# A change to a kernel

A Trainium2 kernel in raw Bass. Each change is traced through the code before it is run; then its result is given, and at the end why.

## The inputs

From the reference program:

~~~python
kernel_name = 'mk_prb_d1_jaxref_r4_c3cc49'
_drawn_inputs = setup_inputs
def setup_inputs(seed: int=0):
    np.random.seed(seed)
    _w = jnp.asarray
    def _L0_attn_setup():
        import jax, jax.numpy as jnp
        import numpy as np
        N_HEAD = 16
        N_EMBED = 512
        N_BLOCK = 512
        THETA = 10000.0
        def _rope_cos_sin(n_head, head_dim):
            freqs = THETA ** (-(jnp.arange(0, head_dim, 2, dtype=jnp.float32) / head_dim))
            t = jnp.arange(n_head, dtype=jnp.float32)
            ang = jnp.outer(t, freqs)
            return (jnp.cos(ang)[None, :, None, :], jnp.sin(ang)[None, :, None, :])
        def _apply_rope(x, cos, sin):
            B, H, T, hd = x.shape
            xp = x.reshape(B, H, T, hd // 2, 2)
            a, b = (xp[..., 0], xp[..., 1])
            out = jnp.stack([a * cos - b * sin, a * sin + b * cos], axis=-1)
            return out.reshape(B, H, T, hd)
        key = jax.random.key(seed)
        ks = jax.random.split(key, 5)
        E = N_EMBED
        x = jax.random.normal(ks[0], (2, 512, E), dtype=jnp.float32)
        s = 1.0 / np.sqrt(E)
        w_attn = jax.random.normal(ks[1], (E, 3 * E), dtype=jnp.float32) * s
        b_attn = jnp.zeros((3 * E,), dtype=jnp.float32)
        w_proj = jax.random.normal(ks[2], (E, E), dtype=jnp.float32) * s
        b_proj = jnp.zeros((E,), dtype=jnp.float32)
        return {'x': x, 'w_attn': w_attn, 'b_attn': b_attn, 'w_proj': w_proj, 'b_proj': b_proj}
    _L0_attn_in = _L0_attn_setup()
    def _L0_ffn_setup():
        import jax, jax.numpy as jnp
        import numpy as np
        TOP_K = 2
        key = jax.random.key(seed)
        k1, k2, k3, k4 = jax.random.split(key, 4)
        B, S, H, I, E = (2, 256, 512, 352, 8)
        hidden_states = jax.random.normal(k1, (B, S, H), dtype=jnp.float32)
        gate_w = jax.random.normal(k2, (E, H), dtype=jnp.float32) * (1.0 / np.sqrt(H))
        w1 = jax.random.normal(k3, (E, 2 * I, H), dtype=jnp.float32) * (1.0 / np.sqrt(H))
        w2 = jax.random.normal(k4, (E, H, I), dtype=jnp.float32) * (1.0 / np.sqrt(I))
        return {'hidden_states': hidden_states, 'gate_w': gate_w, 'w1': w1, 'w2': w2}
    _L0_ffn_in = _L0_ffn_setup()
    _d = {'L0_attn_x': _L0_attn_in['x'], 'L0_attn_w_attn': _L0_attn_in['w_attn'], 'L0_attn_b_attn': _L0_attn_in['b_attn'], 'L0_attn_w_proj': _L0_attn_in['w_proj'], 'L0_attn_b_proj': _L0_attn_in['b_proj'], 'L0_ffn_gate_w': _L0_ffn_in['gate_w'], 'L0_ffn_w1': _L0_ffn_in['w1'], 'L0_ffn_w2': _L0_ffn_in['w2']}
    _x0 = _d['L0_attn_x']
    _d['L0_attn_x'] = jax.random.normal(jax.random.fold_in(jax.random.key(seed), 1), (2, 1024, 512), dtype=_x0.dtype)
    del _x0
    return _d
def setup_inputs(seed=0):
    import zlib
    import numpy as np
    out = dict(_drawn_inputs(seed))
    spreads = {'L0_attn_b_attn': (0.0, 0.8), 'L0_attn_b_proj': (0.0, 0.1)}
    factors = {}
    for name, (base, spread) in spreads.items():
        noise = np.random.default_rng([zlib.crc32(name.encode()), seed]).standard_normal(out[name].shape)
        drawn = base * np.exp(spread * noise) if base else spread * noise
        out[name] = jnp.asarray(drawn.astype(out[name].dtype))
    for name, factor in factors.items():
        out[name] = (out[name] * factor).astype(out[name].dtype)
    return out
~~~

## The kernel

This version passes the check below. Parts that the changes do not touch are left out, as marked.

~~~python
import concourse.bass as bass
from concourse import mybir
from contextlib import ExitStack
F32 = mybir.dt.float32
F32R = mybir.dt.float32r
BF16 = mybir.dt.bfloat16
U32 = mybir.dt.uint32
I32 = mybir.dt.int32
ALU = mybir.AluOpType
ACT = mybir.ActivationFunctionType
AX = mybir.AxisListType
P = 128
B, S, D = 2, 1024, 512
T = B * S
H, HD = 16, 32
DK = D // P
CH = 512
NCH = T // CH
TPC = CH // P
NT = T // P
E, I, TOPK = 8, 352, 2
HG = P // HD
NG = H // HG
QK_TILES = 2 * NG
# ... lines 25 to 29 left out
def as_f32(ap):
    return ap.bitcast(F32)
class Memory:
    def __init__(self, nc, ctx):
        self.nc, self.ctx = nc, ctx
    def sbuf(self, name, shape, dtype):
        return self.ctx.enter_context(self.nc.sbuf_tensor(name, shape, dtype))
    def psum(self, name, shape, dtype=F32):
        return self.ctx.enter_context(self.nc.psum_tensor(name, shape, dtype))
    def sem(self, name):
        return self.ctx.enter_context(self.nc.semaphore(name))
def project_qkv(nc, keep, scratch, x, w_attn, bias_qk, bias_qk_pair, bias_v, gate_t, rope_cos, rope_sin,
                rope_cos_col, rope_sin_col):
    ctx = ExitStack()
    with ctx:
# ... lines 45 to 50 left out
        turned = m.sbuf("turned", [P, DK, D], F32)
# ... lines 52 to 73 left out
        xn = m.sbuf("xn", [P, TPC, D], F32)
        ident, logits = m.sbuf("ident", [P, P], F32), keep["logits"]
        RING = 6
        banks = [m.psum(f"bank{i}", [P, CH]) for i in range(RING)]
        USES = DK + 1 + TPC + QK_TILES + 1
# ... lines 79 to 93 left out
        pool_chain = m.sem("pool_chain")
# ... lines 95 to 116 left out
        def _(sp):
# ... lines 118 to 124 left out
            with sp.Fori(0, NCH) as c:
                sp.wait_ge(xn_done, (c + 1) * TPC)
                sp.dma_start(xn_view[bass.ds(c, 1)].rearrange("c p a d -> (c p) a d"), xn[:]).then_inc(xn_stored, 16)
                for a in range(TPC):
                    sp.wait_ge(v_ready, c * TPC + (a + 1))
                    sp.dma_start(v_view[:, bass.ds(c * TPC + a, 1), :], st_v[:, a:a + 1, :]).then_inc(v_free[a], 16)
                for i in range(QK_TILES):
                    sp.wait_ge(st_ready, c * QK_TILES + (i + 1))
                    sp.dma_start(qk_hi_view[i, :, bass.ds(c * CH, CH)], as_f32(st_hi[:, i % STG, :])).then_inc(st_free[i % STG], 16)
                    sp.dma_start(qk_lo_view[i, :, bass.ds(c * CH, CH)], as_f32(st_lo[:, i % STG, :])).then_inc(st_free[i % STG], 16)
# ... lines 135 to 141 left out
        def _(pool):
            nc.gpsimd.memset(ident[:], 0.0).then_inc(pool_chain, 1)
            pool.wait_ge(pool_chain, 1)
# ... lines 145 to 150 left out
            for i, (lo, hi) in enumerate(parts[1:]):
                w = w_raw[:, :, lo:hi]
                pair = w.rearrange("p k (n two) -> p k n two", two=2)
# ... lines 154 to 159 left out
                last.then_inc(pool_chain, 1)
                done += 1
                pool.wait_ge(pool_chain, done)
                for k in range(DK):
                    last = nc.gpsimd.tensor_tensor(w[:, k, :], w[:, k, :], cos_row[:], ALU.mult)
                last.then_inc(pool_chain, 1)
                done += 1
                pool.wait_ge(pool_chain, done)
                nc.gpsimd.tensor_tensor(w, w, turned[:], ALU.add).then_inc(pool_chain, 1)
                done += 1
                pool.wait_ge(pool_chain, done)
                nc.gpsimd.tensor_copy(w_hi[:, :, lo:hi], w).then_inc(pool_chain, 1)
                done += 1
                pool.wait_ge(pool_chain, done)
                nc.gpsimd.tensor_tensor(w_lo[:, :, lo:hi], w, as_f32(w_hi[:, :, lo:hi]), ALU.subtract).then_inc(wqk_done, 1)
            for c in range(1, NCH):
                pool.wait_ge(rstd_done, 2)
                pool.wait_ge(bank_full, (c - 1) * USES + DK)
                pool.wait_ge(xn_stored, c * 16)
                for a in range(TPC):
                    t = c * TPC + a
                    nc.gpsimd.tensor_scalar(xn[:, a, :], x_raw[:, t, :], mean_var[:, t, 0:1], rstd[:, t:t + 1],
                                            ALU.subtract, ALU.mult).then_inc(xn_done, 1)
        @block.scalar
        def _(act):
# ... lines 185 to 192 left out
            for i in (1, 0, 2):
                lo, hi = parts[i]
                act.dma_start(w_raw[:, :, lo:hi], w_view[:, :, lo:hi]).then_inc(w_in[i], 16)
# ... lines 196 to 199 left out
            nc.scalar.copy(gate_hi[:], gate_raw[:]).then_inc(whi_done, 1)
# ... lines 201 to 210 left out
            nc.scalar.copy(w_hi[:, :, 2 * D:3 * D], w_raw[:, :, 2 * D:3 * D]).then_inc(whi_done, 1)
            act.wait_ge(bias_done, 1)
            with act.Fori(0, NCH) as c:
                for k in range(DK):
                    act.wait_ge(bank_full, c * USES + (k + 1))
                    nc.scalar.copy(xt_hi[:, k, :], banks[k % RING][:]).then_inc(hi_done, 1)
                for i in range(QK_TILES):
                    u = U_QK + i
                    act.wait_ge(bank_full, c * USES + (u + 1))
# ... lines 220 to 223 left out
        def _(dve):
            n = [0]
            def link(ins):
                n[0] += 1
                ins.then_inc(chain, 1)
                dve.wait_ge(chain, n[0])
            def invert(lo, hi, number):
                r, v, t = rstd[:, lo:hi], mean_var[:, lo:hi, 1], newton[:, lo:hi]
                dve.wait_ge(root_done, number)
# ... lines 233 to 237 left out
                dve.wait_ge(rstd_done, number)
# ... lines 239 to 255 left out
            nc.vector.tensor_tensor(gate_lo[:], gate_raw[:], as_f32(gate_hi[:]), ALU.subtract).then_inc(wlo_done, 1)
            dve.wait_ge(whi_done, 2)
            nc.vector.tensor_tensor(w_lo[:, :, 2 * D:3 * D], w_raw[:, :, 2 * D:3 * D], as_f32(w_hi[:, :, 2 * D:3 * D]),
                                    ALU.subtract).then_inc(wlo_done, 1)
# ... lines 260 to 264 left out
            with dve.Fori(0, NCH) as c:
                HI = DK + QK_TILES
                for k in range(DK):
                    dve.wait_ge(hi_done, c * HI + (k + 1))
                    nc.vector.tensor_tensor(xt_lo[:, k, :], banks[k % RING][:], as_f32(xt_hi[:, k, :]),
                                            ALU.subtract).then_inc(bank_free, 1)
                u = U_GATE
                dve.wait_ge(bank_full, c * USES + (u + 1))
                nc.vector.tensor_copy(logits_t[0:E, :], banks[u % RING][0:E, :]).then_inc(bank_free, 1)
                for a in range(TPC):
                    u = U_V + a
                    dve.wait_ge(bank_full, c * USES + (u + 1))
                    dve.wait_ge(v_free[a], (c + 1) * 16)
                    nc.vector.tensor_tensor(st_v[:, a, :], banks[u % RING][:], bias_v_row[:], ALU.add).then_inc(v_ready, 1)
                for i in range(QK_TILES):
                    u = U_QK + i
                    dve.wait_ge(hi_done, c * HI + (DK + i + 1))
                    nc.vector.scalar_tensor_tensor(st_lo[:, i % STG, :], banks[u % RING][:], bias_rot[:, i:i + 1],
                                                   as_f32(st_hi[:, i % STG, :]), ALU.add, ALU.subtract).then_inc(st_ready, 1)
                u = U_LT
                dve.wait_ge(bank_full, c * USES + (u + 1))
                nc.vector.tensor_copy(logits[:, bass.ds(c * TPC, TPC), :],
                                      banks[u % RING][:].rearrange("p (a q) -> p a q", q=P)[:, :, 0:E]).then_inc(bank_free, 1)
        @block.tensor
        def _(pe):
# ... lines 290 to 292 left out
            def claim(c, u):
                if u >= RING:
                    sem, per, number = reads[u - RING]
                    pe.wait_ge(sem, c * per + number + (sem is bank_free))
                else:
                    pe.wait_ge(bank_free, c * (DK + 2) + 1)
# ... lines 299 to 306 left out
            with pe.Fori(0, NCH) as c:
# ... lines 308 to 324 left out
                for i in range(QK_TILES):
                    u = U_QK + i
                    if i % NG == 0:
                        pe.wait_ge(wqk_done, i // NG + 1)
# ... lines 329 to 338 left out
def route(nc, keep, scratch):
    ctx = ExitStack()
    with ctx:
# ... lines 342 to 346 left out
        before = m.sbuf("before", [P, P], BF16)
# ... lines 348 to 364 left out
        place = m.sbuf("place", [P, NT, E], F32)
# ... lines 366 to 371 left out
        consts, pool_chain = m.sem("consts_r"), m.sem("pool_chain_r")
        chain, shift_done, exp_done = m.sem("chain_r"), m.sem("shift_done_r"), m.sem("exp_done_r")
# ... lines 374 to 376 left out
        def _(pool):
            nc.gpsimd.iota(iota_e[:], pattern=[[1, E]], base=0, channel_multiplier=0,
                           allow_small_or_imprecise_dtypes=True).then_inc(consts, 1)
            nc.gpsimd.iota(iota_rows[:], pattern=[[P, NT]], base=0, channel_multiplier=0,
                           allow_small_or_imprecise_dtypes=True).then_inc(consts, 1)
            nc.gpsimd.iota(iota_tile[:], pattern=[[1, SLOT_TILES]], base=0, channel_multiplier=0,
                           allow_small_or_imprecise_dtypes=True).then_inc(consts, 1)
            pool.wait_ge(consts, 3)
            nc.gpsimd.memset(ones[:], 1.0).then_inc(consts, 1)
            nc.gpsimd.memset(before[:], 0.0).then_inc(pool_chain, 1)
            pool.wait_ge(pool_chain, 1)
            nc.gpsimd.affine_select(out=before[:], in_=before[:], compare_op=ALU.is_ge, fill=1.0, base=0,
                                    pattern=[[-1, P]], channel_multiplier=1).then_inc(consts, 1)
        @block.scalar
        def _(act):
            act.wait_ge(shift_done, 1)
            nc.scalar.activation(expd[:], shifted[:], ACT.Exp).then_inc(exp_done, 1)
        @block.tensor
        def _(pe):
            pe.wait_ge(consts, 5)
            pe.wait_ge(both_done, 1)
            rows = both[:].rearrange("p a e -> p (a e)")
            nc.tensor.matmul(rank_ps[:, 0:NT * E], before[:], rows, start=True, stop=True).then_inc(counted, 1)
            nc.tensor.matmul(total_ps[:, 0:NT * E], ones[:], rows, start=True, stop=True).then_inc(counted, 1)
        @block.vector
        def _(dve):
            n = [0]
            def link(ins):
                n[0] += 1
                ins.then_inc(chain, 1)
# ... lines 407 to 411 left out
            V.tensor_tensor(shifted[:], logits[:], per_tile(top1[:]), ALU.subtract).then_inc(shift_done, 1)
            dve.wait_ge(exp_done, 1)
# ... lines 414 to 423 left out
            dve.wait_ge(consts, 5)
# ... lines 425 to 452 left out
            V.tensor_copy(keep["slot"][:], slot_f[:])
# ... lines 454 to 458 left out
def experts(nc, keep, scratch, x, w_proj, b_proj, w1_t, w2_t):
    ctx = ExitStack()
    with ctx:
# ... lines 462 to 467 left out
        ident = m.sbuf("ident3", [P, P], F32)
        RES = 4
        res = m.sbuf("res", [P, RES, D], F32)
        rows = m.sbuf("rows", [P, 2, D], F32)
# ... lines 472 to 478 left out
        down = [m.psum(f"down{r}", [P, CH]) for r in range(2)]
        ident_done, pool_chain = m.sem("ident3_done"), m.sem("pool_chain3")
# ... lines 481 to 484 left out
        biased, proj_full, res_done = m.sem("biased"), m.sem("proj_full"), m.sem("res_done")
        rows_in = [m.sem(f"rows_in{r}") for r in range(2)]
        y_out = [m.sem(f"y_out{r}") for r in range(2)]
        turned, turned_read = m.sem("rows_turned"), m.sem("rows_t_done")
# ... lines 489 to 491 left out
        x_rows = x.rearrange("b (a p) d -> (b a) p d", p=P)
        res_rows = scratch["res"].rearrange("(a p) d -> a p d", p=P)
        in_rows = scratch["routed"].rearrange("(a p) d -> a p d", p=P)
        y_rows = scratch["y"].rearrange("(a p) d -> a p d", p=P)
        block = ctx.enter_context(nc.Block())
        def run_tiles(engine, tile):
            for i in range(4):
                tile(i, i % 2, i // 2)
            with engine.Fori(2, (SLOT_TILES - 1) // 2) as pairs:
# ... lines 501 to 503 left out
        def past(i, least):
            return not isinstance(i, int) or i >= least
        def early(i):
            return isinstance(i, int) and i < 2
        @block.sync
        def _(sp):
            sp.dma_start(wp[:], w_proj.rearrange("(g p) d -> p g d", p=P)).then_inc(wp_in, 16)
            for a in range(NT + 2):
                if a < NT:
# ... lines 513 to 515 left out
                    sp.dma_start(res[:, r, :], x_rows[a]).then_inc(res_in[r], 16)
                if a >= 2:
                    sp.wait_ge(res_done, a - 1)
                    sp.dma_start(res_rows[a - 2], res[:, (a - 2) % RES, :]).then_inc(res_out[(a - 2) % RES], 16)
            def tile(i, r, half):
                if not early(i):
                    sp.wait_ge(turned, i - 1)
                sp.dma_start(rows[:, r:r + 1, :], in_rows[bass.ds(i, 1)].rearrange("a p d -> p a d")).then_inc(rows_in[r], 16)
# ... lines 524 to 527 left out
        def _(pool):
            nc.gpsimd.memset(ident[:], 0.0).then_inc(pool_chain, 1)
            pool.wait_ge(pool_chain, 1)
            nc.gpsimd.affine_select(out=ident[:], in_=ident[:], compare_op=ALU.not_equal, fill=1.0, base=0,
                                    pattern=[[-1, P]], channel_multiplier=1).then_inc(ident_done, 1)
            pool.wait_ge(bp_in, 16)
            for a in range(NT):
                pool.wait_ge(res_in[a % RES], 16 * (a // RES + 1))
                nc.gpsimd.tensor_tensor(res[:, a % RES, :], res[:, a % RES, :], bp[:], ALU.add).then_inc(biased, 1)
            for e in range(E):
                pool.wait_ge(weights_in[e], 3 * 16)
                pool.sem_inc(expert_ready, 1)
            def tile(i, r, half):
                pool.wait_ge(y_read, i + 1)
                pool.dma_start(y_rows[bass.ds(i, 1)].rearrange("a p d -> p a d"), y[:, r:r + 1, :]).then_inc(y_out[r], 16)
            run_tiles(pool, tile)
            pool.wait_ge(y_out[0], 16 * ((SLOT_TILES + 1) // 2))
            pool.wait_ge(y_out[1], 16 * (SLOT_TILES // 2))
        @block.scalar
        def _(act):
# ... lines 548 to 554 stand in the diff
            def rows_to_sbuf(i, r):
                act.wait_ge(turned, i + 1)
                if not early(i):
                    act.wait_ge(gu_full, 2 * (i - 1))
                nc.scalar.copy(rows_t[r][:], turn_ps[:]).then_inc(turned_read, 1)
            def y_to_sbuf(i, r, half):
                act.wait_ge(y_full, i + 1)
                if not early(i):
                    act.wait_ge(y_out[r], half * 16)
                nc.scalar.copy(y[:, r, :], down[r][:]).then_inc(y_read, 1)
            def tile(i, r, half):
                if past(i, 2):
                    y_to_sbuf(i - 2, r, half - 1)
                act.wait_ge(gu_full, i * 2 + 1)
                if past(i, 1):
                    act.wait_ge(hidden_done, i)
                nc.scalar.activation(gated[:], gu[r][0][:, 0:I], ACT.Silu).then_inc(silu_done, 1)
                if not (isinstance(i, int) and i == SLOT_TILES - 1):
# ... lines 573 to 578 left out
        def _(dve):
            for a in range(NT):
                dve.wait_ge(proj_full, a + 1)
                dve.wait_ge(biased, a + 1)
                nc.vector.tensor_tensor(res[:, a % RES, :], gu[a % 2][0][:], res[:, a % RES, :], ALU.add).then_inc(res_done, 1)
# ... lines 584 to 589 left out
            def tile(i, r, half):
                if not (isinstance(i, int) and i == 0):
# ... lines 592 to 600 left out
        def _(pe):
            pe.wait_ge(wp_in, 16)
            for a in range(NT):
                if a >= 2:
                    pe.wait_ge(res_done, a - 1)
                for g in range(NG):
                    last = nc.tensor.matmul(gu[a % 2][0][:], o_t[:, g, a * P:(a + 1) * P], wp[:, g, :],
                                            start=(g == 0), stop=(g == NG - 1))
                last.then_inc(proj_full, 1)
            pe.wait_ge(ident_done, 1)
            pe.wait_ge(res_done, NT)
            def turn_rows(i, r, half):
                pe.wait_ge(rows_in[r], (half + 1) * 16)
                if not (isinstance(i, int) and i == 0):
                    pe.wait_ge(turned_read, i)
                for k in range(DK):
                    last = nc.tensor.transpose(turn_ps[:, k * P:(k + 1) * P], rows[:, r, k * P:(k + 1) * P], ident[:])
                last.then_inc(turned, 1)
            def up(i, r, e, j):
                for k in range(DK):
                    last = nc.tensor.matmul(gu[r][j][:, 0:I], rows_t[r][:, k * P:(k + 1) * P],
                                            w1[:, bass.ds(e, 1), k, j * I:(j + 1) * I].rearrange("p o n -> p (o n)"),
# ... lines 623 to 642 left out
            def tile(i, r, half):
                if past(i, 2):
                    before = expert_of(i - 2)
                e = expert_of(i)
                if past(i, 2):
                    down_product(i - 2, r, before)
# ... lines 649 to 655 left out
                if not (isinstance(i, int) and i == SLOT_TILES - 1):
# ... lines 657 to 663 left out
def combine(nc, keep, scratch, out):
    RINGS = 4
    ctx = ExitStack()
    with ctx:
        m = Memory(nc, ctx)
        first = m.sbuf("first", [P, RINGS, D], F32)
        second = m.sbuf("second", [P, RINGS, D], F32)
        total = m.sbuf("total_out", [P, RINGS, D], F32)
        weight, slot = keep["weight"], keep["slot"]
        got = [[m.sem(f"got{j}{r}") for r in range(RINGS)] for j in range(TOPK)]
# ... lines 674 to 676 left out
        res_rows = scratch["res"].rearrange("(a p) d -> a p d", p=P)
# ... lines 678 to 680 left out
        def _(pool):
            for a in range(NT):
# ... lines 683 to 685 left out
                for j, row in enumerate((first, second)):
                    pool.indirect_dma_start(out=row[:, r, :], out_offset=None, in_=scratch["y"],
                                            in_offset=bass.IndirectOffsetOnAxis(ap=slot[:, j, a:a + 1], axis=0)).then_inc(got[j][r], 16)
# ... lines 689 to 695 left out
                    sp.dma_start(total[:, r, :], res_rows[a]).then_inc(res_in[r], 16)
                if a >= 2:
                    sp.wait_ge(both_added, a - 1)
                    sp.dma_start(out_rows[a - 2], total[:, (a - 2) % RINGS, :]).then_inc(stored[(a - 2) % RINGS], 16)
            for s in stored:
                sp.wait_ge(s, 16 * NT // RINGS)
        @block.vector
        def _(dve):
            for a in range(NT):
                r, nth = a % RINGS, 16 * (a // RINGS + 1)
                dve.wait_ge(res_in[r], nth)
                dve.wait_ge(got[0][r], nth)
                nc.vector.scalar_tensor_tensor(total[:, r, :], first[:, r, :], weight[:, 0, a:a + 1], total[:, r, :],
                                               ALU.mult, ALU.add).then_inc(one_added, 1)
                dve.wait_ge(got[1][r], nth)
# ... lines 711 to 810 stand in the diff
            nc.gpsimd.affine_select(out=mask_m[:], in_=mask_m[:], compare_op=ALU.is_ge, fill=NEG, base=0,
                                    pattern=[[-1, P]], channel_multiplier=1).then_inc(consts, 1)
# ... lines 813 to 980 stand in the diff
        "qk_hi": nc.dram_tensor("qk_hi", [2 * D, T], F32).ap(),
        "qk_lo": nc.dram_tensor("qk_lo", [2 * D, T], F32).ap(),
        "v": nc.dram_tensor("v_all", [T, D], F32).ap(),
        "routed": nc.dram_tensor("routed", [SLOT_TILES * P, D], F32).ap(),
        "y": nc.dram_tensor("y_all", [SLOT_TILES * P, D], F32).ap(),
        "res": nc.dram_tensor("res_all", [T, D], F32).ap(),
        "xn": nc.dram_tensor("xn_all", [T, D], F32).ap(),
    }
    ctx = ExitStack()
    with ctx:
        m = Memory(nc, ctx)
        keep = {"logits": m.sbuf("logits", [P, NT, E], F32)}
        project_qkv(nc, keep, scratch, x, w_attn, bias_qk, bias_qk_pair, bias_v, gate_t, rope_cos, rope_sin,
                    rope_cos_col, rope_sin_col)
        keep["slot"] = m.sbuf("slot", [P, TOPK, NT], U32)
        keep["weight"] = m.sbuf("weight", [P, TOPK, NT], F32)
        keep["tile_expert"] = m.sbuf("tile_expert", [1, SLOT_TILES], I32)
        keep["o_t"] = m.sbuf("o_t", [P, NG, T], F32)
        route(nc, keep, scratch)
        attend(nc, keep, scratch)
        experts(nc, keep, scratch, x, w_proj, b_proj, w1_t, w2_t)
        combine(nc, keep, scratch, out)
def kernel(L0_attn_x, L0_attn_w_attn, L0_attn_b_attn, L0_attn_w_proj, L0_attn_b_proj, L0_ffn_gate_w, L0_ffn_w1, L0_ffn_w2):
# ... lines 1004 to 1006 left out
    half = HD // 2
    freqs = np.float32(10000.0) ** (-(np.arange(0, HD, 2, dtype=np.float32) / np.float32(HD)))
# ... lines 1009 to 1015 left out
    pair = b_qk.reshape(-1, 2)[:, ::-1].reshape(-1)
    laid_out = {
        "x": L0_attn_x, "w_attn": L0_attn_w_attn, "bias_qk": columns(b_qk), "bias_qk_pair": columns(pair),
# ... lines 1019 to 1029 left out
    args.append(nc.dram_tensor("out_0", (B, S, D), F32, kind="ExternalOutput").ap())
# ... lines 1031 to 1033 left out
~~~

## The check

Each version is built for the chip and then run in the instruction-level simulator with its race detector on. The run must end, and the outputs must be finite and agree with the reference within bounds. A version can fail by a data race, a semaphore race, a deadlock, NaN or inf, wrong values, a read of memory that it has not written, or a refusal by the build. The simulator fills memory that was never written with NaN and refuses most reads of bytes that still belong to an earlier tile.

## Change 1, to the kernel above

~~~diff
--- before.py
+++ after.py
@@ -548,7 +548,7 @@
             act.dma_start(bp[:], b_proj.partition_broadcast(P)).then_inc(bp_in, 16)
             for e in range(E):
                 if e:
-                    act.wait_ge(res_done, 2 * e)
+                    act.wait_ge(res_done, min(3 * e, NT))
                 act.dma_start(w1[:, e], w1_t[e].rearrange("(k p) n -> p k n", p=P)).then_inc(weights_in[e], 16)
                 act.dma_start(w2[:, e, 0:2, :], w2_t[e, 0:2 * P, :].rearrange("(k p) n -> p k n", p=P)).then_inc(weights_in[e], 16)
                 act.dma_start(w2[0:I - 2 * P, e, 2, :], w2_t[e, 2 * P:I, :]).then_inc(weights_in[e], 16)
@@ -711,100 +711,129 @@
                 dve.wait_ge(one_added, a + 1)
                 nc.vector.scalar_tensor_tensor(total[:, r, :], second[:, r, :], weight[:, 1, a:a + 1], total[:, r, :],
                                                ALU.mult, ALU.add).then_inc(both_added, 1)
-def attend(nc, keep, scratch, extra=None):
-    ROUNDS = B * NG
+def attend(nc, keep, scratch):
+    PAIR = 2
+    PAIRS = HG // PAIR
+    SETS = B * PAIRS
+    ROUNDS = NG * SETS
     TQ = S // P
+    NC = S // CH
     STACK = 3 * HD + 2
-    steps = [(c, pair, j) for c in range(S // CH) for pair in range(HG // 2) for j in range((c + 1) * TPC)]
+    steps = [(c, j) for c in range(NC) for j in range((c + 1) * TPC)]
     NS = len(steps)
-    units = [(h, i, c) for h in range(HG) for i in range(TQ) for c in range(i // TPC + 1)]
+    units = [(h, i, c) for h in range(PAIR) for i in range(TQ) for c in range(i // TPC + 1)]
     NU = len(units)
-    FIRST, PER = 5, 3
-    USES = NU + 2
-    TURN = FIRST + (NU + PER - 1) // PER
+    PER = NU // NS
+    RING = 3
+    TURN_STEP = 2
+    TURN_AT = TURN_STEP * PER
+    TURN_BANK = TURN_AT % RING
+    def place(u):
+        return u + (u >= TURN_AT)
+    def bank_at(at):
+        return 1 if at == NU else at % RING
+    def bank_before(at, turned):
+        back, bank = 0, bank_at(at)
+        while True:
+            at -= 1
+            if at < 0:
+                back, at = back + 1, NU
+            if bank_at(at) == bank and (turned or at != TURN_AT):
+                return back, at
     ctx = ExitStack()
     with ctx:
         m = Memory(nc, ctx)
-        q_st = [m.sbuf(f"q_stack{b}", [P, HG, S], F32R) for b in range(B)]
-        k_st = [m.sbuf(f"k_stack{b}", [P, HG, S], F32R) for b in range(B)]
-        v_st = [m.sbuf(f"v_ones{b}", [P, TQ, HG, 2 * HD], F32) for b in range(B)]
+        q_st = [m.sbuf(f"q_stack{i}", [P, PAIR, S], F32R) for i in range(SETS)]
+        k_st = [m.sbuf(f"k_stack{i}", [P, PAIR, S], F32R) for i in range(SETS)]
+        v_st = [m.sbuf(f"v_ones{i}", [P, TQ, PAIR, 2 * HD], F32) for i in range(SETS)]
         PR = 3
-        probs = m.sbuf("probs", [P, PR, 2, CH], F32)
-        o_raw = m.sbuf("o_raw", [P, 2, CH], F32)
-        sums = m.sbuf("sums", [P, 2, CH], F32)
-        inv = m.sbuf("inv", [P, 2, CH], F32)
-        mx = m.sbuf("mx", [P, HG, TQ], F32)
-        mx_far = m.sbuf("mx_far", [P, HG, TQ - TPC], F32)
-        row_hi = m.sbuf("row_hi", [HG * TQ, P], F32R)
-        row_lo = m.sbuf("row_lo", [HG * TQ, P], F32R)
+        probs = m.sbuf("probs", [P, PR, PAIR, CH], F32)
+        o_raw = m.sbuf("o_raw", [P, NC, CH], F32)
+        sums = m.sbuf("sums", [P, NC, CH], F32)
+        inv = m.sbuf("inv", [P, NC, CH], F32)
+        mx = [m.sbuf(f"mx{i}", [P, PAIR, TQ], F32) for i in range(2)]
+        mx_far = m.sbuf("mx_far", [P, PAIR, TQ - TPC], F32)
+        row_hi = m.sbuf("row_hi", [PAIR * TQ, P], F32R)
+        row_lo = m.sbuf("row_lo", [PAIR * TQ, P], F32R)
         ident = m.sbuf("ident2", [P, P], F32)
         ident16 = m.sbuf("ident16", [P, P], BF16)
         mask_m = m.sbuf("mask_m", [P, P], BF16)
         mask_t = m.sbuf("mask_t", [P, P], BF16)
+        XR = 4
+        x_rows = m.sbuf("x_rows", [P, XR, D], F32)
         o_t = keep["o_t"]
-        st = [[m.psum(f"scores_t{r}{h}", [P, CH]) for h in range(2)] for r in range(2)]
-        ot = [m.psum(f"o_acc{r}", [P, CH]) for r in range(2)]
-        mb = [m.psum(f"maxima{r}", [P, CH]) for r in range(2)]
-        x_rows = m.sbuf("x_rows", [P, 2, D], F32)
-        x_rows_in = [m.sem(f"x_rows_in{r}") for r in range(2)]
-        scattered = [m.sem(f"scattered{r}") for r in range(2)]
-        xn_rows = scratch["xn"].rearrange("(a p) d -> a p d", p=P)
-        consts = m.sem("consts")
-        minus_ones = m.sem("minus_ones")
-        pool_chain = m.sem("pool_chain2")
-        loaded = [m.sem(f"stack_in{b}") for b in range(B)]
+        scores_t = [m.psum(f"scores_t{r}", [P, CH]) for r in range(RING)]
+        o_acc = [m.psum(f"o_acc{c}", [P, CH]) for c in range(NC)]
+        mb = [m.psum(f"maxima{r}", [P, CH]) for r in range(RING)]
+        x_rows_in = [m.sem(f"x_rows_in{r}") for r in range(XR)]
+        scattered = [m.sem(f"scattered{r}") for r in range(XR)]
+        blank, consts, minus_ones = m.sem("blank"), m.sem("consts"), m.sem("minus_ones")
+        loaded = [m.sem(f"stack_in{i}") for i in range(SETS)]
         row_in = m.sem("row_in")
         m_full = m.sem("m_full")
         m_free = m.sem("m_free")
-        mx_done = m.sem("mx_done")
-        far_done = m.sem("far_done")
-        row_hi_done = m.sem("row_hi_done")
+        mx_done, turned = m.sem("mx_done"), m.sem("mx_turned")
+        row_hi_done, row_lo_done = m.sem("row_hi_done"), m.sem("row_lo_done")
         st_full = m.sem("st_full")
         exp_done = m.sem("exp_done")
         pv_done = m.sem("pv_done")
-        ot_free = m.sem("ot_free")
+        o_read = m.sem("o_read")
         norm_done = m.sem("norm_done")
         inv_done = m.sem("inv_done")
-        LOADS = 6 + TQ
+        QUARTERS = TPC
+        LOADS = 6 + PAIR
+        NORMS = NC * QUARTERS
         def stack_rows(name):
             return scratch[name].rearrange("(r h d) t -> r d h t", r=2, d=HD)
-        v_rows = scratch["v"].rearrange("(a p) (h d) -> p a h d", p=P, d=HD)
+        v_rows = scratch["v"].rearrange("(a p) (h d) -> h p a d", p=P, d=HD)
+        xn_rows = scratch["xn"].rearrange("(a p) d -> a p d", p=P)
         block = ctx.enter_context(nc.Block())
+        def run_rounds(engine, round_):
+            round_(0, 0, 0)
+            with engine.Fori(0, NG - 1) as g:
+                for s in range(1, SETS + 1):
+                    round_(g * SETS + s, s % SETS, g + s // SETS)
+            for s in range(1, SETS):
+                round_((NG - 1) * SETS + s, s, NG - 1)
+        def below(n, number):
+            return n < number if isinstance(n, int) else number > 1
         @block.sync
         def _(sp):
-            for s, n in ((m_free, 2), (exp_done, 4), (pv_done, 3), (ot_free, 2), (norm_done, 8)):
+            for s, n in ((exp_done, RING), (pv_done, PR), (o_read, NC), (norm_done, NORMS)):
                 sp.sem_inc(s, n)
-            def load(g, b):
-                heads, toks = bass.ds(g * HG, HG), slice(b * S, (b + 1) * S)
-                for part, r, (hi0, hi1, lo) in ((q_st[b], 0, (0, 2, 1)), (k_st[b], 1, (0, 1, 2))):
+            def load(i, g):
+                b, pair = i // PAIRS, i % PAIRS
+                toks = slice(b * S, (b + 1) * S)
+                for part, r, (hi0, hi1, lo) in ((q_st[i], 0, (0, 2, 1)), (k_st[i], 1, (0, 1, 2))):
                     for at, name in ((hi0, "qk_hi"), (lo, "qk_lo"), (hi1, "qk_hi")):
-                        sp.dma_start(as_f32(part[at * HD:(at + 1) * HD, :, :]), stack_rows(name)[r, :, heads, toks]).then_inc(loaded[b], 16)
-                for a in range(TQ):
-                    sp.dma_start(v_st[b][:, a, :, 0:HD], v_rows[:, b * TQ + a, heads, :]).then_inc(loaded[b], 16)
-            def rows(n, b):
-                sp.wait_ge(m_free, n * USES + (USES + 2))
+                        sp.dma_start(as_f32(part[at * HD:(at + 1) * HD, :, :]),
+                                     stack_rows(name)[r, :, bass.ds(g * HG + pair * PAIR, PAIR), toks]).then_inc(loaded[i], 16)
+                for h in range(PAIR):
+                    src = v_rows[bass.ds(g * HG + pair * PAIR + h, 1), :, b * TQ:(b + 1) * TQ, :]
+                    sp.dma_start(v_st[i][:, :, h, 0:HD], src.rearrange("o p a d -> (o p) a d")).then_inc(loaded[i], 16)
+            def rows(n, i):
+                sp.wait_ge(row_lo_done, n + 1)
                 for at, row in ((3 * HD, row_hi), (3 * HD + 1, row_lo)):
-                    sp.dma_start(as_f32(q_st[b][at:at + 1, :, :].rearrange("o h (i t) -> o (h i) t", t=P)),
+                    sp.dma_start(as_f32(q_st[i][at:at + 1, :, :].rearrange("o h (i t) -> o (h i) t", t=P)),
                                  as_f32(row[:])).then_inc(row_in, 16)
-            load(0, 0)
-            load(0, 1)
+            def round_(n, i, g):
+                if below(n, ROUNDS - 3):
+                    if not (isinstance(n, int) and n == 0):
+                        sp.wait_ge(pv_done, n * NS + PR)
+                    load((i + 3) % SETS, g + (i + 3) // SETS)
+                if below(n, ROUNDS - 1):
+                    rows(n + 1, (i + 1) % SETS)
+            for i in range(3):
+                load(i, 0)
             rows(0, 0)
-            with sp.Fori(0, NG - 1) as g:
-                for b in range(B):
-                    n = g * B + b
-                    rows(n + 1, 1 - b)
-                    sp.wait_ge(pv_done, n * NS + (NS + 3))
-                    load(g + 1, b)
-            rows(ROUNDS - 1, 1)
+            run_rounds(sp, round_)
         @block.gpsimd
         def _(pool):
-            nc.gpsimd.memset(ident[:], 0.0).then_inc(pool_chain, 1)
-            nc.gpsimd.memset(ident16[:], 0.0).then_inc(pool_chain, 1)
-            nc.gpsimd.memset(mask_m[:], 0.0).then_inc(pool_chain, 1)
-            nc.gpsimd.memset(mask_t[:], 0.0).then_inc(pool_chain, 1)
-            for b in range(B):
-                nc.gpsimd.memset(v_st[b][:, :, :, HD:2 * HD], 1.0).then_inc(consts, 1)
-            pool.wait_ge(pool_chain, 4)
+            for t in (ident, ident16, mask_m, mask_t):
+                nc.gpsimd.memset(t[:], 0.0).then_inc(blank, 1)
+            for i in range(SETS):
+                nc.gpsimd.memset(v_st[i][:, :, :, HD:2 * HD], 1.0).then_inc(consts, 1)
+            pool.wait_ge(blank, 4)
             for t in (ident, ident16):
                 nc.gpsimd.affine_select(out=t[:], in_=t[:], compare_op=ALU.not_equal, fill=1.0, base=0,
                                         pattern=[[-1, P]], channel_multiplier=1).then_inc(consts, 1)
@@ -813,168 +842,184 @@
             nc.gpsimd.affine_select(out=mask_t[:], in_=mask_t[:], compare_op=ALU.is_ge, fill=NEG, base=0,
                                     pattern=[[1, P]], channel_multiplier=-1).then_inc(consts, 1)
             for a in range(NT):
-                r = a % 2
-                if a >= 2:
-                    pool.wait_ge(scattered[r], 16 * TOPK * (a // 2))
+                r = a % XR
+                if a >= XR:
+                    pool.wait_ge(scattered[r], 16 * TOPK * (a // XR))
                 pool.dma_start(x_rows[:, r, :], xn_rows[a]).then_inc(x_rows_in[r], 16)
-                pool.wait_ge(x_rows_in[r], 16 * (a // 2 + 1))
+                pool.wait_ge(x_rows_in[r], 16 * (a // XR + 1))
                 for j in range(TOPK):
                     pool.indirect_dma_start(out=scratch["routed"], out_offset=bass.IndirectOffsetOnAxis(
                         ap=keep["slot"][:, j, a:a + 1], axis=0), in_=x_rows[:, r, :], in_offset=None).then_inc(scattered[r], 16)
             for s in scattered:
-                pool.wait_ge(s, 16 * TOPK * NT // 2)
+                pool.wait_ge(s, 16 * TOPK * NT // XR)
         @block.scalar
         def _(act):
             def row_high(n):
-                act.wait_ge(m_full, n * (NU + 1) + (NU + 1))
+                act.wait_ge(turned, n + 1)
                 if not (isinstance(n, int) and n == 0):
                     act.wait_ge(row_in, n * 32)
-                nc.scalar.copy(row_hi[:], mb[NU % 2][0:HG * TQ, 0:P]).then_inc(row_hi_done, 1)
-            def round_(n, b, more):
-                for k, (c, pair, j) in enumerate(steps):
+                nc.scalar.copy(row_hi[:], mb[TURN_BANK][0:PAIR * TQ, 0:P]).then_inc(row_hi_done, 1)
+            def o_out(n, i, c, h, row):
+                at = (i % PAIRS * PAIR + h) * HD
+                to = (o_raw, sums)[row][at:at + HD, c, :]
+                if h == 0 and row == 0:
+                    act.wait_ge(pv_done, n * NS + ((c + 1) * (c + 2) // 2 * TPC + PR))
+                    if i % PAIRS == 0:
+                        act.wait_ge(norm_done, n * (NORMS // PAIRS) + (c + 1) * QUARTERS)
+                ins = nc.scalar.copy(to, o_acc[c][(2 * h + row) * HD:(2 * h + row + 1) * HD, :])
+                if h == 1 and row == 1:
+                    ins.then_inc(o_read, 1)
+            def round_(n, i, g):
+                for k, (c, j) in enumerate(steps):
                     w = min(CH, (c + 1) * CH - j * P)
-                    r, slot = k % 2, k % PR
-                    for h in range(2):
-                        act.wait_ge(st_full, n * (2 * NS) + (2 * k + h + 1))
-                        act.wait_ge(pv_done, n * NS + (k + 1))
-                        nc.scalar.activation(probs[:, slot, h, 0:w], st[r][h][:, 0:w], ACT.Exp).then_inc(exp_done, 1)
-                    for e, (ce, pe_, je) in enumerate(steps):
-                        if je == (ce + 1) * TPC - 1 and (k == e + 1 or (k == e == NS - 1)):
-                            o_out(n, ce, pe_, e)
-                    if more and k == TURN:
+                    for h in range(PAIR):
+                        e = PAIR * k + h
+                        act.wait_ge(st_full, n * (PAIR * NS) + (e + 1))
+                        if h == 0:
+                            act.wait_ge(pv_done, n * NS + (k + 1))
+                        nc.scalar.activation(probs[:, k % PR, h, 0:w], scores_t[e % RING][:, 0:w], ACT.Exp).then_inc(exp_done, 1)
+                        if k in (1, 2) and not (isinstance(n, int) and n == 0):
+                            o_out(n - 1, (i - 1) % SETS, 1, k - 1, h)
+                        if k in (TPC + 1, TPC + 2):
+                            o_out(n, i, 0, k - TPC - 1, h)
+                    if k == TURN_STEP + 1 and below(n, ROUNDS - 1):
                         row_high(n + 1)
-            def o_out(n, c, pair, e):
-                seg = 2 * c + pair
-                act.wait_ge(pv_done, n * NS + (e + 4))
-                act.wait_ge(norm_done, n * 8 + (4 * c + 4))
-                for h in range(2):
-                    at = (2 * pair + h) * HD
-                    nc.scalar.copy(o_raw[at:at + HD, c, :], ot[seg % 2][2 * HD * h:2 * HD * h + HD, :])
-                    last = nc.scalar.copy(sums[at:at + HD, c, :], ot[seg % 2][2 * HD * h + HD:2 * HD * (h + 1), :])
-                last.then_inc(ot_free, 1)
             row_high(0)
-            with act.Fori(0, NG - 1) as g:
-                for b in range(B):
-                    round_(g * B + b, b, True)
-            round_(ROUNDS - 2, 0, True)
-            round_(ROUNDS - 1, 1, False)
+            run_rounds(act, round_)
+            for h in range(PAIR):
+                for row in range(2):
+                    o_out(ROUNDS - 1, SETS - 1, 1, h, row)
         @block.vector
         def _(dve):
-            def unit(n, u):
-                h, i, c = units[u]
-                w = min(CH, (i + 1) * P - c * CH)
-                dve.wait_ge(m_full, n * (NU + 1) + (u + 1))
-                to = mx[:, h, i:i + 1] if c == 0 else mx_far[:, h, i - TPC:i - TPC + 1]
-                nc.vector.tensor_reduce(to, mb[u % 2][:, 0:w], AX.X, ALU.max).then_inc(m_free, 1)
-            def join(n):
-                dve.wait_ge(m_free, n * USES + (NU + 2))
-                nc.vector.tensor_tensor(mx[:, :, TPC:TQ], mx[:, :, TPC:TQ], mx_far[:], ALU.max).then_inc(mx_done, 1)
+            def unit(n, i, u):
+                h, t, c = units[u]
+                w = min(CH, (t + 1) * P - c * CH)
+                dve.wait_ge(m_full, n * NU + (u + 1))
+                to = mx[i % 2][:, h, t:t + 1] if c == 0 else mx_far[:, h, t - TPC:t - TPC + 1]
+                nc.vector.tensor_reduce(to, mb[bank_at(place(u))][:, 0:w], AX.X, ALU.max).then_inc(m_free, 1)
+            def join(n, i):
+                dve.wait_ge(m_free, n * NU + NU)
+                far = mx[i % 2][:, :, TPC:TQ]
+                nc.vector.tensor_tensor(far, far, mx_far[:], ALU.max).then_inc(mx_done, 1)
             def row_low(n):
                 dve.wait_ge(row_hi_done, n + 1)
-                if not (isinstance(n, int) and n == 0):
-                    dve.wait_ge(row_in, n * 32)
-                nc.vector.tensor_tensor(row_lo[:], mb[NU % 2][0:HG * TQ, 0:P], as_f32(row_hi[:]), ALU.subtract).then_inc(m_free, 2)
-            def norm(n, g, b, c, q):
-                cols = slice(q * P, (q + 1) * P)
-                dve.wait_ge(ot_free, n * 4 + (2 * c + 2 + 2))
-                dve.wait_ge(norm_done, n * 8 + (4 * c + q + 1))
+                nc.vector.tensor_tensor(row_lo[:], mb[TURN_BANK][0:PAIR * TQ, 0:P], as_f32(row_hi[:]), ALU.subtract).then_inc(row_lo_done, 1)
+            def norm(n, i, g, c, q):
+                b, cols = i // PAIRS, slice(q * P, (q + 1) * P)
+                number = (n - 1) * (NORMS // PAIRS) + (c * QUARTERS + q + 1)
+                dve.wait_ge(o_read, n * NC + (c + 1 + NC))
+                dve.wait_ge(norm_done, number)
                 nc.vector.reciprocal(inv[:, c, cols], sums[:, c, cols]).then_inc(inv_done, 1)
-                dve.wait_ge(inv_done, n * 8 + (4 * c + q + 1))
+                dve.wait_ge(inv_done, number)
                 nc.vector.scalar_tensor_tensor(o_t[:, bass.ds(g, 1), b * S + c * CH + q * P:b * S + c * CH + (q + 1) * P],
                                                o_raw[:, c:c + 1, cols], SCALE, inv[:, c:c + 1, cols], ALU.mult, ALU.mult).then_inc(norm_done, 1)
-            def round_(n, g, b, more):
+            def round_(n, i, g):
                 for k in range(NS):
-                    if more:
-                        for u in range((k - FIRST) * PER, (k - FIRST + 1) * PER):
-                            if 0 <= u < NU:
-                                unit(n + 1, u)
-                        if k == TURN - 1:
-                            join(n + 1)
-                    if 9 <= k < 13:
-                        norm(n, g, b, 0, k - 9)
-                if more:
-                    row_low(n + 1)
-                for q in range(4):
-                    norm(n, g, b, 1, q)
-            for b in range(B):
-                nc.vector.memset(as_f32(k_st[b][3 * HD:STACK, :, :]), -1.0).then_inc(minus_ones, 1)
+                    if below(n, ROUNDS - 2):
+                        for u in range(k * PER, (k + 1) * PER):
+                            unit(n + 2, (i + 2) % SETS, u)
+                    if k == TURN_STEP + 2 and below(n, ROUNDS - 1):
+                        row_low(n + 1)
+                    if i % PAIRS == PAIRS - 1 and TPC + 4 <= k:
+                        norm(n, i, g, 0, k - TPC - 4)
+                    if i % PAIRS == 0 and TPC + 1 <= k <= TPC + 4 and not (isinstance(n, int) and n == 0):
+                        norm(n - 1, (i - 1) % SETS, g - (i == 0), 1, k - TPC - 1)
+                if below(n, ROUNDS - 2):
+                    join(n + 2, (i + 2) % SETS)
+            for i in range(SETS):
+                nc.vector.memset(as_f32(k_st[i][3 * HD:STACK, :, :]), -1.0).then_inc(minus_ones, 1)
             for u in range(NU):
-                unit(0, u)
-            join(0)
-            row_low(0)
-            with dve.Fori(0, NG - 1) as g:
-                for b in range(B):
-                    round_(g * B + b, g, b, True)
-            round_(ROUNDS - 2, NG - 1, 0, True)
-            round_(ROUNDS - 1, NG - 1, 1, False)
+                unit(0, 0, u)
+            join(0, 0)
+            for u in range(NU):
+                unit(1, 1, u)
+                if u == TURN_AT + 2:
+                    row_low(0)
+            join(1, 1)
+            run_rounds(dve, round_)
+            for q in range(QUARTERS):
+                norm(ROUNDS - 1, SETS - 1, NG - 1, 1, q)
         @block.tensor
         def _(pe):
-            def unit(n, b, u):
-                h, i, c = units[u]
-                w = min(CH, (i + 1) * P - c * CH)
-                diag = i // TPC == c
-                pe.wait_ge(m_free, n * USES + max(u + 1, 2))
-                out = mb[u % 2]
-                last = nc.tensor.matmul(out[:, 0:w], q_st[b][0:3 * HD, h, i * P:(i + 1) * P],
-                                        k_st[b][0:3 * HD, h, c * CH:c * CH + w], start=True, stop=not diag)
+            def claim(n, at):
+                first = isinstance(n, int) and n <= 1
+                back, before = bank_before(at, not (first and n == 0))
+                if first and n == 1 and back and before == TURN_AT:
+                    assert False
+                if first and n - back < 0:
+                    return
+                if before == TURN_AT:
+                    pe.wait_ge(row_lo_done, n - back)
+                else:
+                    pe.wait_ge(m_free, (n - back) * NU + (before - (before > TURN_AT) + 1))
+            def unit(n, i, u):
+                h, t, c = units[u]
+                w = min(CH, (t + 1) * P - c * CH)
+                diag = t // TPC == c
+                claim(n, place(u))
+                out = mb[bank_at(place(u))]
+                last = nc.tensor.matmul(out[:, 0:w], q_st[i][0:3 * HD, h, t * P:(t + 1) * P],
+                                        k_st[i][0:3 * HD, h, c * CH:c * CH + w], start=True, stop=not diag)
                 if diag:
                     last = nc.tensor.matmul(out[:, w - P:w], ident16[:], mask_m[:], start=False, stop=True)
                 last.then_inc(m_full, 1)
-            def turn(n):
+            def turn(n, i, frame):
                 pe.wait_ge(mx_done, n + 1)
-                pe.wait_ge(m_free, n * USES + (NU + 1))
-                nc.tensor.transpose(mb[NU % 2][0:HG * TQ, 0:P], mx[:].rearrange("p h i -> p (h i)"), ident[:]).then_inc(m_full, 1)
-            def scores(n, b, k):
-                c, pair, j = steps[k]
+                claim(frame, TURN_AT)
+                nc.tensor.transpose(mb[TURN_BANK][0:PAIR * TQ, 0:P], mx[i % 2][:].rearrange("p h i -> p (h i)"), ident[:]).then_inc(turned, 1)
+            def scores(n, i, k, h):
+                c, j = steps[k]
                 t0 = max(c * CH, j * P)
                 w = (c + 1) * CH - t0
                 diag = j >= c * TPC
-                pe.wait_ge(exp_done, n * (2 * NS) + (2 * k + 2))
-                for h in range(2):
-                    out = st[k % 2][h]
-                    head = 2 * pair + h
-                    last = nc.tensor.matmul(out[:, 0:w], k_st[b][0:STACK, head, j * P:(j + 1) * P],
-                                            q_st[b][0:STACK, head, t0:t0 + w], start=True, stop=not diag)
-                    if diag:
-                        last = nc.tensor.matmul(out[:, 0:P], ident16[:], mask_t[:], start=False, stop=True)
-                    last.then_inc(st_full, 1)
-            def values(n, b, k):
-                c, pair, j = steps[k]
+                e = PAIR * k + h
+                pe.wait_ge(exp_done, n * (PAIR * NS) + (e + 1))
+                out = scores_t[e % RING]
+                last = nc.tensor.matmul(out[:, 0:w], k_st[i][0:STACK, h, j * P:(j + 1) * P],
+                                        q_st[i][0:STACK, h, t0:t0 + w], start=True, stop=not diag)
+                if diag:
+                    last = nc.tensor.matmul(out[:, 0:P], ident16[:], mask_t[:], start=False, stop=True)
+                last.then_inc(st_full, 1)
+            def values(n, i, k):
+                c, j = steps[k]
                 w = min(CH, (c + 1) * CH - j * P)
-                seg = 2 * c + pair
                 if j == 0:
-                    pe.wait_ge(ot_free, n * 4 + (seg + 1))
-                pe.wait_ge(exp_done, n * (2 * NS) + (2 * k + 2 + 4))
-                for h in range(2):
-                    last = nc.tensor.matmul(ot[seg % 2][2 * HD * h:2 * HD * (h + 1), CH - w:CH], v_st[b][:, j, 2 * pair + h, :],
+                    pe.wait_ge(o_read, n * NC + (c + 1))
+                pe.wait_ge(exp_done, n * (PAIR * NS) + (PAIR * (k + 1) + RING))
+                for h in range(PAIR):
+                    last = nc.tensor.matmul(o_acc[c][2 * HD * h:2 * HD * (h + 1), CH - w:CH], v_st[i][:, j, h, :],
                                             probs[:, k % PR, h, 0:w], start=(j == 0), stop=(j == (c + 1) * TPC - 1))
                 last.then_inc(pv_done, 1)
-            def round_(n, g, b, more):
-                pe.wait_ge(row_in, n * 32 + 32)
-                scores(n, b, 0)
+            def round_(n, i, g):
+                if below(n, ROUNDS - 2):
+                    pe.wait_ge(loaded[(i + 2) % SETS], (g + ((i + 2) // SETS + 1)) * 16 * LOADS)
                 for k in range(NS):
-                    if k + 1 < NS:
-                        scores(n, b, k + 1)
-                    if more:
-                        if k == FIRST:
-                            pe.wait_ge(loaded[1 - b], (g + b + 1) * 16 * LOADS)
-                        for u in range((k - FIRST) * PER, (k - FIRST + 1) * PER):
-                            if 0 <= u < NU:
-                                unit(n + 1, 1 - b, u)
-                        if k == TURN:
-                            turn(n + 1)
-                    values(n, b, k)
-            pe.wait_ge(consts, 6)
-            pe.wait_ge(minus_ones, 2)
+                    if k == TURN_STEP and below(n, ROUNDS - 1):
+                        turn(n + 1, (i + 1) % SETS, n + 2)
+                    for h in range(PAIR):
+                        if k + 1 < NS:
+                            scores(n, i, k + 1, h)
+                        elif below(n, ROUNDS - 1):
+                            if h == 0:
+                                pe.wait_ge(row_in, n * 32 + 64)
+                            scores(n + 1, (i + 1) % SETS, 0, h)
+                        if below(n, ROUNDS - 2):
+                            unit(n + 2, (i + 2) % SETS, k * PER + h)
+                    values(n, i, k)
+            pe.wait_ge(consts, SETS + 4)
+            pe.wait_ge(minus_ones, SETS)
             pe.wait_ge(loaded[0], 16 * LOADS)
             for u in range(NU):
                 unit(0, 0, u)
-            turn(0)
-            with pe.Fori(0, NG - 1) as g:
-                for b in range(B):
-                    round_(g * B + b, g, b, True)
-            round_(ROUNDS - 2, NG - 1, 0, True)
-            round_(ROUNDS - 1, NG - 1, 1, False)
+            pe.wait_ge(loaded[1], 16 * LOADS)
+            for u in range(NU):
+                if u == TURN_AT:
+                    turn(0, 0, 1)
+                unit(1, 1, u)
+            pe.wait_ge(row_in, 32)
+            for h in range(PAIR):
+                scores(0, 0, 0, h)
+            run_rounds(pe, round_)
 def attention_and_experts(nc, x, w_attn, bias_qk, bias_qk_pair, bias_v, w_proj, b_proj, gate_t, w1_t, w2_t,
                           rope_cos, rope_sin, rope_cos_col, rope_sin_col, out):
     scratch = {
~~~

### Trace

1. Hunks in order.
   - `experts`, ACT weight loads: the `res_done` threshold goes from `2 * e` to `min(3 * e, NT)`.
   - `attend`, sizes and helpers: rounds now cover one head pair of one batch, with new helpers `place`, `bank_at` and `bank_before`.
   - `attend`, buffers: four sets of `q_st`/`k_st`/`v_st`, two `mx`, `x_rows` with 4 slots, and PSUM as `scores_t` x3, `o_acc` x2, `mb` x3. New semaphores are `turned`, `row_lo_done`, `o_read` and `blank`.
   - SP: new `load`, `rows`, `run_rounds` and preset increments.
   - Pool: the scatter ring goes from 2 to 4.
   - ACT: `row_high`, `o_out` and `round_` are rewritten.
   - DVE: `unit`, `join`, `row_low`, `norm` and their placement are rewritten.
   - PE: `claim`, `unit`, `turn`, `scores`, `values` and the prologue are rewritten.

2. Constants. PAIRS=2, SETS=4, ROUNDS=16, TQ=8, NC=2. `steps` has 4+8=12 entries, so NS=12. `units` has 2*(4+8)=24, so NU=24 and PER=2. TURN_AT=4 and TURN_BANK=4%3=1. `place(u)` is u for u<4 and u+1 from u=4 on, so places run 0..24; place 24 is forced to bank 1. PSUM takes 3+2+3=8 banks of 2 KiB, exactly the 8 that the Trainium skill's PSUM page gives.

3. Experts hunk. For e=1..7 the thresholds are 3,6,9,12,15,16,16. Can ACT wait for more than arrives? `res_done` gets one increment per `a`, 16 in all, and the projection matmuls wait on `wp_in` and `res_done`, not on weights. The `min` caps it at NT=16, so this closes.

4. Score ring. `scores_t[e % 3]` is written after `exp_done >= n*24 + e + 1`, with a preset of 3. For e=3 that is 4, meaning exp 0 is done. 24 is a multiple of 3, so the ring holds its phase across rounds. `probs` has 3 slots and `pv_done >= n*12 + k + 1` with preset 3; at k=3 that is 4, so `values` 0 is done. Both counts close.

5. `o_acc` and `norm`. `o_read` is preset to 2 and gets one increment per (n, c). `values` for n=1, c=0 waits for 3, met after `o_out(0, c=0)`. The norm for n=1, c=0 waits for 1*2+(0+1+2)=5; increments by then are 2+(0,0),(0,1),(1,0)=5. `norm_done` is preset to 8; `o_out` at n=2, c=0 waits for 12, which is the four c=0 norms of n=1. Closed.

6. `mx_far` is single. Can `unit(1, 1, 4)` overwrite it while `join(0, 0)` reads it? PE issues `turn(0, 0, 1)` before unit 4, and `turn` has `pe.wait_ge(mx_done, n + 1)`, which `join` increments. The DVE write waits for `m_full` of unit 4, so the read comes first. That closes it.

7. Maxima banks in the prologue, `unit(0, 0, u)`. With n=0 the call is `bank_before(at, False)`, which skips place 4. Place 7 goes back over 6 (bank 0), 5 (bank 2), 4 (bank 1, skipped), 3 (bank 0), 2 (bank 2), 1 (bank 1), giving (0, 1): wait `m_free >= 0*24 + 2`. DVE reaches units in the same order, so all 24 run and `m_full` ends at 24, `m_free` at 24. `join(0, 0)` sets `mx_done` to 1.

8. The second prologue pass, n=1, on PE. Place 0 gives (1, 21): back to frame 0, `m_free >= 21`, since place 21 is unit 20. Places 1 and 2 give (1, 24) and (1, 23). The `assert False` is not hit, because no place with `back` set returns TURN_AT. Units 0..3 issue. At u=4 comes `turn(0, 0, 1)`: `mx_done >= 1` holds, and `claim(1, 4)` finds place 1, so `m_free >= 26`, met by DVE's unit 1. The transpose writes `mb[1]` and `turned` becomes 1. Then unit 4 (place 5, bank 2) and unit 5 (place 6, bank 0) issue. `m_full` stands at 24+6=30.

9. Unit 6 on PE: place 7, bank 7%3=1, the bank that holds the transpose. `bank_before(7, True)` visits 6 (bank 0), 5 (bank 2), 4 (bank 1) and returns (0, 4). So `if before == TURN_AT: pe.wait_ge(row_lo_done, n - back)` waits for `row_lo_done >= 1`. Who gives that 1? The only increment is in `row_low`: `.then_inc(row_lo_done, 1)`. The preset list `(exp_done, RING), (pv_done, PR), (o_read, NC), (norm_done, NORMS)` does not include it.

10. Where does DVE issue `row_low(0)`? The prologue is
`for u in range(NU): unit(1, 1, u)` followed inside the loop by `if u == TURN_AT + 2: row_low(0)`. TURN_AT+2=6, so `row_low(0)` stands after `unit(1, 1, 6)`. That unit first executes `dve.wait_ge(m_full, n * NU + (u + 1))` = 24+7 = 31. `m_full` is 30 and its 31st increment belongs to PE's unit 6; `turn` now increments `turned`, not `m_full`. DVE therefore waits for PE's unit 6, and PE's unit 6 waits for a DVE instruction queued behind that wait.

11. Could an engine pass its wait? The Trainium skill's PSUM page calls the VectorE queue strict FIFO, and its TensorE page lets only weight loads move ahead while matmuls keep program order. Neither wait can be skipped. ACT does its part: `row_high(0)` sees `turned >= 1` and sets `row_hi_done`, which only enables the unreachable `row_low(0)`. So the cycle is closed with two engines.

12. The steady loop, for comparison. At k=3 DVE runs units 6 and 7 of round n+2, while `row_low(n + 1)` stands at `k == TURN_STEP + 2` = 4. PE's unit 6 of that frame waits for `row_lo_done >= n+2`, which that `row_low` would supply. The same crossing repeats, so the placement is consistent rather than a single slip in the count.

13. Does anything fail sooner? `below` and `claim` with an integer n evaluate in Python. Set loads touch rows 0..95 of `k_st` and the -1 memset rows 96..97, disjoint. The Pool ring of 4 waits 16*2*(a//4), matching two scatters per use, and the final wait of 128 per slot matches 4 uses. The accesses to `mx_far` and the maxima banks met before unit 6 of the second pass are ordered by steps 6 to 8, and the reads of the matmul operands by PE's waits on `loaded` and `consts`.

14. Weighing: the forecast is a hang that every schedule meets in the attention prologue, with PE held at `row_lo_done >= 1` and DVE at `m_full >= 31`. No race or bad value was found ahead of it.

Verdict before the run: it deadlocks (chance of passing: 3 in 100).

### Result

The version deadlocked.

~~~text
DeadlockException: Deadlock detected!
simulate(): machine quiescent with 52 timeline(s) still parked — deadlock:
  core 0 I-1022: parked on SemWait { wait: SyncWait { sync_type: semaphore, id: 167, ant_name: Some("row_lo_done"), wait_mode: sem_ge_imm, wait_value: Some(1), wait_reg: None }, receive_overhead_ns: 0 }
  core 0 I-1372: parked on SemWait { wait: SyncWait { sync_type: semaphore, id: 168, ant_name: Some("st_full"), wait_mode: sem_ge_imm, wait_value: Some(1), wait_reg: None }, receive_overhead_ns: 4 }
  core 0 I-2386: parked on SemWait { wait: SyncWait { sync_type: semaphore, id: 162, ant_name: Some("m_full"), wait_mode: sem_ge_imm, wait_value: Some(31), wait_reg: None }, receive_overhead_ns: 7 }
[cut]
~~~

## Trying a fix

Steps 9, 10 and 12 found it: I-1022 is SP in `rows(0, 0)`, at the same `row_lo_done` 1 that PE waits for, the `m_full` 31 line DVE; `st_full` 1 is downstream, the rest cut. `row_low` must precede unit 6 in both places. Likewise unreachable: round 14's `claim(16, TURN_AT)` wants `m_free` 386 of 384; `mx_done` 16 already covers it.

~~~diff
--- before.py
+++ after.py
@@ -919,5 +919,5 @@
                         for u in range(k * PER, (k + 1) * PER):
                             unit(n + 2, (i + 2) % SETS, u)
-                    if k == TURN_STEP + 2 and below(n, ROUNDS - 1):
+                    if k == TURN_STEP and below(n, ROUNDS - 1):
                         row_low(n + 1)
                     if i % PAIRS == PAIRS - 1 and TPC + 4 <= k:
@@ -934,5 +934,5 @@
             for u in range(NU):
                 unit(1, 1, u)
-                if u == TURN_AT + 2:
+                if u == TURN_AT + 1:
                     row_low(0)
             join(1, 1)
@@ -966,5 +966,6 @@
             def turn(n, i, frame):
                 pe.wait_ge(mx_done, n + 1)
-                claim(frame, TURN_AT)
+                if below(frame, ROUNDS):
+                    claim(frame, TURN_AT)
                 nc.tensor.transpose(mb[TURN_BANK][0:PAIR * TQ, 0:P], mx[i % 2][:].rearrange("p h i -> p (h i)"), ident[:]).then_inc(turned, 1)
             def scores(n, i, k, h):
~~~

`row_low` now follows unit 5, whose matmuls PE issues without it. ACT reaches `row_high` through step 3, whose scores PE issues at k=2, so no new cycle forms. The last `turn` is ordered after every maxima read by `mx_done`, since `join(15)` follows `m_free` 384. The remaining risk is a race or a wrong value that the early hang hid; the counts recounted for `o_read`, `norm_done` and `row_in` close. Chance of passing: 85 in 100.

The patched version passed the check.

The pass confirms the moves of `row_low` and the guard as a set; no hunk was run alone, and the patched version was not run on a chip. It cures the fault: `row_low` sits exactly between units 5 and 6 in both places, and the guard drops only frame 16's `m_free` wait, so the banks and sets of the change stay. The message names no engine; that PE and DVE are the two in the cycle comes from the code.

## Why change 1 failed

A wait cannot be met when its only increment sits behind it in a cycle of two queues. The code decides this; the Trainium skill's PSUM page calls VectorE's queue strict FIFO and keeps matmuls in program order, so a chip would hang too; not run there. Before change 1 the transpose followed all units of its round, and the next round's units followed `row_low`, so nothing crossed.

The second fault has its own rule: a wait's threshold must not exceed what all its producers give. A claim for a frame without units asks for reads that never come. The recount shows this one; the first hang ended its run before round 14, and the later run had the guard already.

The trace in hindsight. Step 10 decided it, with step 9: the message prints `m_full` 31 of step 10, and `row_lo_done` 1, the value of step 9, at SP's wait.

Step 6 is false in "`unit(1, 1, 4)` overwrite it" and "The DVE write waits for `m_full` of unit 4": `units[4]` is (0, 4, 0), so c=0 and it writes `mx[1]`; the first writer of `mx_far` is unit 5, (0, 4, 1). The closing still holds, because PE issues `turn` before unit 5 as well.

The other recounted numbers agree: 26 for the transpose's claim, 30 increments before unit 6, and `n+2` in step 12. Step 12 holds by the code, though the failing run stopped before the loop. The trace did not follow `claim` into round 14, where `turn` passes frame 16 and `m_free` falls two short.

To carry over. When a ring of PSUM banks is shared with a transpose, run both queues by hand to the first reuse of the transpose's bank, and check that the reader which frees it does not stand behind a wait for the matmul that reuses it, in its own queue or in one it depends on. Then recount each claim in the last rounds, where the frame it names may have no units.
